# A change to a kernel

A Trainium2 kernel in raw Bass for eight cores. Each change is traced through the code before it is run; then its result is given, and at the end why.

## The kernel

This version passes the check below. Parts that the changes do not touch are left out, as marked.

~~~python
import numpy as np
from contextlib import ExitStack
import concourse.bass as bass
import concourse.mybir as mybir
from concourse.bass_utils import run_bass_kernel_spmd
F32 = mybir.dt.float32
BF16 = mybir.dt.bfloat16
F8 = mybir.dt.float8e4
AF = mybir.ActivationFunctionType
ALU = mybir.AluOpType
AX = mybir.AxisListType
D = 1024
# ... lines 13 to 15 left out
INNER = 4096
MAGIC = 12582912.0
PERM = [2 * (m % 4) + m // 4 for m in range(8)]
def build_nc(seq_len=4096):
    NTT = seq_len // 128
    NG = NTT // 2
    nc = bass.Bass("TRN2", target_bir_lowering=False)
    x_d = nc.dram_tensor("x", [seq_len, D], F32, kind="ExternalInput").ap()
# ... lines 24 to 28 left out
    alog_d = nc.dram_tensor("alog", [1, NH], F32, kind="ExternalInput").ap()
    nw_d = nc.dram_tensor("nw", [1, DV], F32, kind="ExternalInput").ap()
    wout_d = nc.dram_tensor("wout", [D, D], F32, kind="ExternalInput").ap()
    wg_d = nc.dram_tensor("wg", [INNER, D], F32, kind="ExternalInput").ap()
    wu_d = nc.dram_tensor("wu", [INNER, D], F32, kind="ExternalInput").ap()
# ... lines 34 to 39 stand in the diff
    def sbt(name, shape, dt):
        return es.enter_context(nc.sbuf_tensor(name, shape, dt))
    def pst(name, shape, dt):
        return es.enter_context(nc.psum_tensor(name, shape, dt))
# ... lines 44 to 58 left out
    s_xr = [sem("x_residual0"), sem("x_residual1")]
# ... lines 60 to 82 left out
    s_sb = sem("state_bf16")
    s_sf = sem("state_f32")
# ... lines 85 to 90 left out
    s_ss = sem("o_meansq")
# ... lines 92 to 95 left out
    s_lv = sem("x1_stats")
# ... lines 97 to 112 stand in the diff
    s_xqm = sem("xq_transposed")
# ... lines 114 to 127 left out
    s_pst = sem("p_rstd")
# ... lines 129 to 134 stand in the diff
    Gb = Gp[:].bitcast(BF16)
# ... lines 136 to 139 left out
    pmisc = Gp[:, 512:1024]
    pbbf = pbig.bitcast(BF16)
    esA = ExitStack()
    def sA(name, shape, dt):
# ... lines 144 to 159 stand in the diff
    strict = sA("strict", [128, 64], F32)
# ... lines 161 to 177 left out
    EX = sA("EX", [128, 2 * 96], F32)
# ... lines 179 to 184 stand in the diff
    Mt = sA("Mt", [128, 2 * 1024], BF16)
# ... lines 186 to 193 left out
    Pn = sA("Pn", [128, 1024], BF16)
# ... lines 195 to 203 stand in the diff
    hnfm = sA("hnfm", [128, 1024], BF16)
# ... lines 205 to 210 stand in the diff
        return esB.enter_context(nc.sbuf_tensor(name, shape, dt))
# ... lines 212 to 229 stand in the diff
    xqfm = sB("xqfm", [128, 2 * 1024], BF16)
    sil = sB("sil", [128, 2 * 512], F32)
    h2 = sB("h2", [128, 4096], F32)
    hmx = sB("hmx", [128, 8], F32)
    hq = sB("hq", [128, 4096], BF16)
# ... lines 235 to 245 left out
    def has_item(t):
        return 0 <= item(t, 0)[0] < NG
    def has_tile(t):
        return 0 <= t < NTT
    def has_ba(t):
# ... lines 251 to 262 stand in the diff
    unit_at = {}
# ... lines 264 to 266 left out
    def gbank(u):
        b = unit_at[u][0]
        return Gp[:, b * 512:(b + 1) * 512]
    def gbank_bf(u):
        b = unit_at[u][0]
        return Gb[:, b * 1024:(b + 1) * 1024]
    def wait_filled(e, u):
        b, n = unit_at[u]
        e.wait_ge(s_gm[b], n + 1)
    def wait_emptied(e, u):
        b, n = unit_at[u]
        e.wait_ge(s_ge[b], n + 1)
    def wait_bank_free(e, u):
        b, n = unit_at[u]
        if n >= 1:
            e.wait_ge(s_ge[b], n)
    def filled(u):
        return s_gm[unit_at[u][0]]
    def emptied(u):
        return s_ge[unit_at[u][0]]
    def stream(t, k):
        return 4 * (t + 3) + k
    def rows(b):
        return slice(b * 64, b * 64 + 64)
# ... lines 291 to 301 left out
    def head(buf, p, b, base=0):
        return buf[rows(b), base + p * 64: base + (p + 1) * 64]
    def heads(ap, n):
        return ap.rearrange("p (h c) -> p h c", h=n)
    def tt16(buf, tau, base, par):
        o = ((tau // 2) % 2) * par + base + (tau % 2) * 16
# ... lines 308 to 310 left out
        return EX[:, o:o + 8]
# ... lines 312 to 330 stand in the diff
            return wqkv_d[r * 128:(r + 1) * 128, :]
# ... lines 332 to 351 left out
    def sync_setup(e):
# ... lines 353 to 356 left out
        for oc in range(16):
# ... lines 358 to 363 stand in the diff
            e.wait_ge(s_xb[tau % 2], 16 * (tau // 2 + 1))
            if tau // 2 >= 2:
                wait_filled(e, ("qkv", 2 * (tau // 2) - 6, 3))
# ... lines 367 to 382 stand in the diff
            if p >= 1:
                wait_filled(e, ("OUT", p - 1, 1))
# ... lines 385 to 415 stand in the diff
                p = t - 2
                e.wait_ge(s_po, p + 1)
                e.dma_start(out=out_d[p * 128:(p + 1) * 128, :], in_=ot[p % 2][:]).then_inc(s_out[p % 2], 16)
        e.wait_ge(s_out[0], 16 * (NTT // 2))
        e.wait_ge(s_out[1], 16 * (NTT // 2))
    def pool_setup(e):
        e.memset(identB[:], 0.0)
        e.drain()
        e.affine_select(out=identB[:], in_=identB[:], compare_op=ALU.not_equal, fill=1.0, base=0,
                        pattern=[[-1, 128]], channel_multiplier=1)
        e.drain().then_inc(s_gc, 1)
        pool_xload(e, 0)
        pool_xload(e, 1)
# ... lines 429 to 442 stand in the diff
        e.drain()
        e.memset(onesA[64:128, :], 0.0)
# ... lines 445 to 456 stand in the diff
        e.memset(TI[0:64, 64:128], 0.0)
        e.drain()
        e.tensor_tensor(out=strict[:], in0=tri[:], in1=I64[:], op=ALU.subtract)
        e.drain().then_inc(s_gc, 1)
# ... lines 461 to 466 left out
    def pool_halo(e, t, k):
        g, m = item(t, k)
        if has_item(t):
            wait_filled(e, ("conv", t, k))
# ... lines 471 to 475 left out
    def pool_xload(e, tau):
        if has_tile(tau):
            if tau >= 2:
# ... lines 479 to 484 stand in the diff
        e.wait_ge(s_o, p + 1)
        wait_emptied(e, ("z", p, 1))
        e.tensor_tensor(out=OW[:], in0=OW[:], in1=zs[:, (p % 4) * 1024:(p % 4 + 1) * 1024],
                        op=ALU.mult).then_inc(s_og, 1)
    def pool_y0(e, tau):
        if not has_tile(tau):
            return
        if tau == 0:
            e.wait_ge(s_wtm, 33)
        e.wait_ge(s_lt, 2 * tau + 2)
        e.wait_ge(s_pw, 2 * tau)
        e.tensor_tensor(out=NYh[:, :, 64:128], in0=bc_tri(I64[:]), in1=heads(N0[:], 16),
                        op=ALU.subtract).then_inc(s_y0, 1)
    def pool_slot(e, t):
# ... lines 499 to 501 left out
        if has_tile(t):
            wait_emptied(e, ("kvk", t, 0))
# ... lines 504 to 507 left out
            e.tensor_tensor(out=KL[:].rearrange("p (j r c) -> p j r c", j=8, r=2), in0=kv, in1=lam,
                            op=ALU.mult).then_inc(s_kl, 1)
            e.wait_ge(s_ku, 2 * t)
            e.wait_ge(s_wb, t // 2 + 1)
# ... lines 512 to 518 stand in the diff
                wait_emptied(e, ("E", t + 1, h))
                e.tensor_tensor(out=Eb[:, h * 512:(h + 1) * 512], in0=Eb[:, h * 512:(h + 1) * 512],
                                in1=btri[:, h * 512:(h + 1) * 512], op=ALU.mult).then_inc(s_eb, 1)
        if has_stexp(t):
# ... lines 523 to 525 left out
            e.tensor_tensor(out=wb[:, (g % 2) * 32:(g % 2) * 32 + 32], in0=EX[:, (g % 2) * 96 + 32:(g % 2) * 96 + 64],
                            in1=beta[:, (g % 2) * 32:(g % 2) * 32 + 32], op=ALU.mult).then_inc(s_wb, 1)
        pool_halo(e, t, 0)
# ... lines 529 to 534 stand in the diff
            e.tensor_scalar(out=zn[:], in0=zz[:], scalar1=0.0, scalar2=-2.0, op0=ALU.max, op1=ALU.mult)
            e.tensor_scalar(out=rl[:], in0=zz[:], scalar1=0.0, scalar2=None, op0=ALU.max)
# ... lines 537 to 546 stand in the diff
            e.tensor_tensor(out=bP[:], in0=rl[:], in1=bL[:], op=ALU.add)
            e.drain()
            e.tensor_tensor(out=gs.rearrange("p (a h) -> p a h", a=2), in0=bP[:].rearrange("p (a h) -> p a h", a=2),
                            in1=negexpA[:].unsqueeze(1).broadcast_to([128, 2, 16]), op=ALU.mult).then_inc(s_gv, 1)
            e.wait_ge(s_bb, g + 1)
            e.drain()
# ... lines 553 to 559 stand in the diff
            q = (t - 1) % 2
            e.tensor_tensor(out=lnv1[:, 4 + q:5 + q], in0=lnv1[:, 2 + q:3 + q], in1=negh[:, 0:1], op=ALU.pow)
# ... lines 562 to 567 stand in the diff
            return
# ... lines 569 to 574 stand in the diff
                        op=ALU.mult).then_inc(s_gt, 1)
# ... lines 576 to 627 left out
    def u_z(e, tau, zc):
        u = ("z", tau, zc)
        if u not in unit_at:
            return
        wait_bank_free(e, u)
        e.wait_ge(s_xf[tau % 2], 128 * (tau // 2 + 1))
        for ic in range(8):
            r = e.matmul(gbank(u), lhsT=xf(tau, ic), rhs=wzT[:, ic * D + zc * 512: ic * D + (zc + 1) * 512],
                         start=(ic == 0), stop=(ic == 7))
        r.then_inc(filled(u), 1)
# ... lines 638 to 671 left out
        e.matmul(gbank(u), lhsT=TG[:], rhs=gtri[:, h * 512:(h + 1) * 512], start=True,
                 stop=True).then_inc(filled(u), 1)
# ... lines 674 to 694 left out
    def u_QK(e, tau, hf):
# ... lines 696 to 709 left out
        r.then_inc(filled(u), 1)
    def u_NT(e, tau):
# ... lines 712 to 716 left out
        for p in range(16):
            for b in range(2):
# ... lines 719 to 724 stand in the diff
            return
        wait_bank_free(e, u)
        e.wait_ge(s_hnf, 128 * (tau + 1))
        for m in range(8):
            r = e.matmul(gbank(u), lhsT=hnfm[:, m * 128:(m + 1) * 128],
                         rhs=woutT[:, m * D + oc2 * 512: m * D + (oc2 + 1) * 512], start=(m == 0), stop=(m == 7))
        r.then_inc(filled(u), 1)
# ... lines 732 to 771 left out
    def pe_PW(e, t, hf):
        if not has_tile(t):
            return
        e.wait_ge(s_rd[hf], 6 * t + 6)
        if hf == 0:
            e.wait_ge(s_kl, t + 1)
            wait_emptied(e, ("kvv", t, 0))
        for s in range(8):
            p = 8 * hf + s
            for b in range(2):
                e.matmul(Fp[rows(hf), b * 512 + s * 64: b * 512 + (s + 1) * 64], lhsT=head(KL, p, b),
                         rhs=NY[rows(b), p * 128 + 64:(p + 1) * 128], start=True, stop=True)
        for s in range(8):
            p = 8 * hf + s
            for b in range(2):
                r = e.matmul(Fp[rows(b), (4 + hf) * 512 + s * 64:(4 + hf) * 512 + (s + 1) * 64],
                             lhsT=NY[rows(b), p * 128 + 64:(p + 1) * 128], rhs=head(vtm, p, b), start=True, stop=True)
        r.then_inc(s_pw, 1)
    def pe_PS(e, t, b):
        if not has_tile(t):
            return
        e.wait_ge(s_pn, t + 1)
        e.wait_ge(s_sb, 2 * t + b)
        for s in range(8):
            for hf in range(2):
                r = e.matmul(Fp[rows(b), (2 + hf) * 512 + s * 64:(2 + hf) * 512 + (s + 1) * 64],
                             lhsT=Pn[rows(hf), b * 512 + s * 64: b * 512 + (s + 1) * 64],
                             rhs=Sb[rows(hf), s * 64:(s + 1) * 64], start=True, stop=True)
        r.then_inc(s_ps, 1)
        for blk in range(4):
            for hf in range(2):
                r = e.matmul(Fp[rows(b), hf * 512 + blk * 128: hf * 512 + (blk + 1) * 128],
                             lhsT=qkv_ch(t, blk)[rows(hf), b * 64:(b + 1) * 64],
                             rhs=Sb[rows(hf), blk * 128:(blk + 1) * 128], start=True, stop=True)
        r.then_inc(s_qs, 1)
    def pe_KU(e, t, b):
        if not has_tile(t):
            return
        e.wait_ge(s_kb, t + 1)
        e.wait_ge(s_wv, 2 * t + b + 1)
        for hf in range(2):
            e.wait_ge(s_u, 4 * t + 2 * b + hf + 1)
            for s in range(8):
                p = 8 * hf + s
                r = e.matmul(Fp[rows(hf), (4 + b) * 512 + s * 64:(4 + b) * 512 + (s + 1) * 64],
                             lhsT=head(KB, p, b), rhs=head(Ut, p, b), start=True, stop=True)
        r.then_inc(s_ku, 1)
    def pe_MU(e, t):
        if not has_tile(t):
            return
        wait_emptied(e, ("QK", t, 0))
        wait_emptied(e, ("QK", t, 1))
# ... lines 824 to 829 left out
    def pe_slot(e, t):
# ... lines 831 to 834 left out
# ... lines 835 to 843 stand in the diff
        u_ba(e, t)
        u_z(e, t + 3, 0)
        pe_round(e, t, 4, 1)
# ... lines 847 to 869 stand in the diff
        pe_MU(e, t)
    def pe_phase1(e):
# ... lines 872 to 877 left out
        for t in range(T0, TN):
            if t == -1:
                pe_weights(e, 25, 33)
            if t == 0:
# ... lines 882 to 904 stand in the diff
        if t >= 1:
            e.wait_ge(s_hqf, 4 * (t - 1))
        for ic in range(8):
            r = e.transpose(TB[0][:, ic * 128:(ic + 1) * 128], in_=xq[:, ic * 128:(ic + 1) * 128], identity=identB[:])
        r.then_inc(s_xqm, 1)
    def pe_ht(e, t, q):
# ... lines 911 to 913 left out
        elif q == 0:
            e.wait_ge(s_xqf, min(t + 2, NTT))
        else:
            e.wait_ge(s_hqf, 4 * t)
        for i in range(8):
            kk = 8 * q + i
            r = e.transpose(TB[q % 2][:, i * 128:(i + 1) * 128], in_=hq[:, kk * 128:(kk + 1) * 128],
                            identity=identB[:])
        r.then_inc(s_hqm, 1)
    def pe_gu(e, t, cc):
# ... lines 924 to 936 left out
        for ic in range(8):
            r = e.matmul(psu, lhsT=xqfm[:, xb + ic * 128: xb + (ic + 1) * 128],
                         rhs=wu8[:, ic * INNER + cc * 512: ic * INNER + (cc + 1) * 512],
                         start=(ic == 0), stop=(ic == 7))
# ... lines 941 to 946 stand in the diff
            for oc in range(2):
                r = e.matmul(psolA if oc == 0 else psolB, lhsT=hqfm[:, kk * 128:(kk + 1) * 128],
                             rhs=wd8[:, kk * 1024 + oc * 512: kk * 1024 + (oc + 1) * 512],
# ... lines 950 to 956 stand in the diff
# ... lines 957 to 1027 left out
    def v_W(e, t, hf):
# ... lines 1029 to 1031 left out
        e.tensor_copy(out=OW[:, hf * 512:(hf + 1) * 512], in_=Fbank(4 + hf)).then_inc(s_wv, 1)
    def v_U(e, t, b):
# ... lines 1034 to 1037 left out
        for hf in range(2):
            e.tensor_tensor(out=Ut[rows(b), hf * 512:(hf + 1) * 512], in0=Fp[rows(b), (2 + hf) * 512:(3 + hf) * 512],
                            in1=OW[rows(b), hf * 512:(hf + 1) * 512], op=ALU.add).then_inc(s_u, 1)
    def v_S(e, t, b):
        if not has_tile(t):
# ... lines 1043 to 1050 stand in the diff
        e.wait_ge(s_qs, 2 * t + 2)
        e.wait_ge(s_u, 4 * t + 4)
        e.tensor_tensor(out=heads(OW[:], 16), in0=heads(Fbank(0, 2), 16),
                        in1=tt16(EX, t, 0, 96).unsqueeze(2).broadcast_to([128, 16, 64]),
                        op=ALU.mult).then_inc(s_t1, 1)
    def v_O(e, t):
# ... lines 1057 to 1060 left out
        e.tensor_tensor(out=OW[:], in0=Fbank(2, 2), in1=OW[:], op=ALU.add).then_inc(s_o, 1)
# ... lines 1062 to 1076 left out
    def v_OUT(e, p, oc2):
        u = ("OUT", p, oc2)
        if u not in unit_at:
            return
        xt = x1t[:, (p % 2) * 1024 + oc2 * 512:(p % 2) * 1024 + (oc2 + 1) * 512]
        wait_filled(e, u)
        e.wait_ge(s_xr[p % 2], 16 * (p // 2 + 1))
        e.tensor_tensor(out=xt, in0=gbank(u), in1=xt, op=ALU.add).then_inc(emptied(u), 1)
    def v_bn(e, p, oc2):
        u = ("OUT", p, oc2)
        if u not in unit_at:
            return
        xt = x1t[:, (p % 2) * 1024 + oc2 * 512:(p % 2) * 1024 + (oc2 + 1) * 512]
        wait_emptied(e, u)
        e.bn_stats(out=bst1[:, oc2 * 6:(oc2 + 1) * 6], in_=xt).then_inc(s_st, 1)
# ... lines 1092 to 1101 left out
    def v_ba(e, t):
# ... lines 1103 to 1109 left out
        e.tensor_scalar(out=bX[:, 32:64].rearrange("p (a h) -> p a h", a=2), in0=ps[:, :, 0, :], scalar1=-1.0,
                        scalar2=87.0, op0=ALU.mult, op1=ALU.min).then_inc(emptied(u), 1)
    def v_beta(e, t):
        if not has_ba(t):
            return
        g = t // 2 + 1
        e.wait_ge(s_bl, g + 1)
# ... lines 1117 to 1135 stand in the diff
        v_QK(e, t + 1, 1)
        v_round(e, t, 6, 1)
# ... lines 1138 to 1151 stand in the diff
    def v_phase1(e):
        v_setup(e)
        e.wait_ge(s_gc, 2)
        for t in range(T0, TN):
# ... lines 1156 to 1189 stand in the diff
        if t >= 2:
            e.wait_ge(s_sil, 8 * (t - 1))
        e.drain()
        e.tensor_reduce(out=xsc[:, 0:1], in_=src[:], axis=AX.X, op=ALU.max, apply_absolute_value=True)
        e.drain()
        e.tensor_scalar(out=xsc[:, 1:2], in0=xsc[:, 0:1], scalar1=1e-5, scalar2=1.0 / 127.0, op0=ALU.max, op1=ALU.mult)
        e.drain()
        e.reciprocal(out=xsc[:, 2:3], in_=xsc[:, 1:2])
        e.tensor_mul(out=xsc[:, 4 + 2 * (t % 2):5 + 2 * (t % 2)], in0=xsc[:, 1:2], in1=srep[:, 0:1])
        e.tensor_mul(out=xsc[:, 5 + 2 * (t % 2):6 + 2 * (t % 2)], in0=xsc[:, 1:2], in1=srep[:, 1:2])
        e.drain()
        e.tensor_scalar(out=xqy[:], in0=src[:], scalar1=xsc[:, 2:3], scalar2=MAGIC, op0=ALU.mult,
                        op1=ALU.add).then_inc(s_xqy, 1)
# ... lines 1203 to 1225 left out
        e.reciprocal(out=hsc[:, 2:3], in_=hsc[:, 1:2]).then_inc(s_sc, 1)
# ... lines 1227 to 1233 left out
    def v_post(e, p):
# ... lines 1235 to 1241 left out
        e.scalar_tensor_tensor(out=o[:, 512:1024], in0=psolB, scalar=hsc[:, 4 + p % 2:5 + p % 2],
                               in1=x1g[p % 3][:, 512:1024], op0=ALU.mult, op1=ALU.add).then_inc(s_pr, 1)
# ... lines 1244 to 1246 left out
        e.drain()
        e.bn_aggr(out=lnv[:, 0:2], in_=bst[:])
        e.drain()
        e.tensor_copy(out=lnv[:, 6 + p % 2:7 + p % 2], in_=lnv[:, 0:1])
        e.tensor_scalar(out=lnv[:, 2 + p % 2:3 + p % 2], in0=lnv[:, 1:2], scalar1=1e-5, scalar2=None,
                        op0=ALU.add).then_inc(s_pv, 1)
    def v_norm(e, p):
        o = ot[p % 2]
        e.wait_ge(s_pst, p + 1)
# ... lines 1256 to 1262 stand in the diff
                v_h(e, t, cc)
                if cc == 1 and t >= 2:
                    v_norm(e, t - 2)
                if cc == 3 and t + 1 < NTT:
# ... lines 1267 to 1298 left out
    def a_conv(e, t, k):
        u = ("conv", t, k)
        if u not in unit_at:
            return
        g, m = item(t, k)
        wait_filled(e, u)
        o = (g % 2) * 4096 + 2 * m * 256
        e.activation(out=qkvs[:, o:o + 512], in_=gbank(u), func=AF.Silu).then_inc(emptied(u), 1)
# ... lines 1307 to 1331 left out
    def a_kvv(e, tau):
# ... lines 1333 to 1337 left out
        e.activation(out=vtm[:], in_=gbank_bf(u), func=AF.Identity).then_inc(emptied(u), 1)
    def a_NT(e, tau):
# ... lines 1340 to 1343 left out
        e.activation(out=Nt0[:], in_=gbank_bf(u), func=AF.Identity).then_inc(emptied(u), 1)
    def a_sq(e, p):
        if not has_tile(p):
# ... lines 1347 to 1352 stand in the diff
            return
        e.wait_ge(s_bx, t // 2 + 2)
        e.activation(out=bE[:], in_=bX[:], func=AF.Exp)
        e.drain()
        e.activation(out=bL[:], in_=bE[:, 0:32], func=AF.Ln, bias=onecol[:, 0:1]).then_inc(s_bl, 1)
    def a_st(e, t):
# ... lines 1359 to 1362 left out
        e.activation(out=EXr[:], in_=gbank(u)[:, 0:96], func=AF.Identity).then_inc(emptied(u), 1)
    def a_stexp(e, t):
# ... lines 1365 to 1367 left out
        wait_emptied(e, ("st", t - 1, 0))
# ... lines 1369 to 1372 left out
    def a_ln(e, p):
        if not has_tile(p):
            return
        q = p % 2
# ... lines 1377 to 1382 stand in the diff
        e.wait_ge(s_pw, 2 * t + 2)
        e.activation(out=Pn[:], in_=Fbank(0, 2), func=AF.Identity, scale=-1.0).then_inc(s_pn, 1)
# ... lines 1385 to 1390 stand in the diff
# ... lines 1391 to 1393 left out
        a_conv(e, t, 0)
        a_round(e, t, 3, 0)
        a_kvk(e, t + 1)
# ... lines 1397 to 1416 stand in the diff
    def s_phase1(e):
        s_setup(e)
        e.wait_ge(s_vset, 1)
        for t in range(T0, TN):
# ... lines 1421 to 1438 stand in the diff
    def a_ht(e, t, q):
        e.wait_ge(s_hqm, 4 * t + q + 1)
        e.activation(out=hqfm[:, q * 1024:(q + 1) * 1024], in_=TB[q % 2], func=AF.Copy).then_inc(s_hqf, 1)
    def s_ffn(e):
        a_xt(e, 0)
        for t in range(NTT):
            for cc in range(8):
# ... lines 1446 to 1450 left out
                e.activation(out=sil[:, (cc % 2) * 512:(cc % 2) * 512 + 512], in_=psg, func=AF.Silu,
                             scale=xsc[:, 4 + 2 * (t % 2):5 + 2 * (t % 2)]).then_inc(s_sil, 1)
# ... lines 1453 to 1457 left out
            for q in range(4):
                e.activation(out=h2[:, q * 1024:(q + 1) * 1024], in_=h2[:, q * 1024:(q + 1) * 1024], func=AF.Identity,
                             scale=hsc[:, 2:3], bias=mgc[:, 0:1]).then_inc(s_ya, 1)
        for q in range(4):
            a_ht(e, NTT - 1, q)
    with es:
        with nc.Block() as blk:
# ... lines 1465 to 1471 stand in the diff
                pool_setup(e)
                pool_phase1(e)
                pool_ffn(e)
# ... lines 1475 to 1491 stand in the diff
    return [2 * PERM[p // 2] + p % 2 for p in range(NH)]
# ... lines 1493 to 1523 left out
~~~

## The check

Each version is built for the chip and then run in the instruction-level simulator with its race detector on. The run must end, and the outputs must be finite and agree with the reference within bounds. A version can fail by a data race, a semaphore race, a deadlock, NaN or inf, wrong values, a read of memory that it has not written, or a refusal by the build. The simulator fills memory that was never written with NaN and refuses most reads of bytes that still belong to an earlier tile.

## Change 1, to the kernel above

~~~diff
--- before.py
+++ after.py
@@ -34,6 +34,7 @@
     wd_d = nc.dram_tensor("wd", [D, INNER], F32, kind="ExternalInput").ap()
     out_d = nc.dram_tensor("out", [seq_len, D], F32, kind="ExternalOutput").ap()
     x1_d = nc.dram_tensor("x1s", [seq_len, D], F32, kind="Internal").ap()
+    w8_d = nc.dram_tensor("w8s", [128, 3 * 8 * INNER], F8, kind="Internal").ap()
     es = ExitStack()
     def sem(name):
         return es.enter_context(nc.semaphore(name))
@@ -97,16 +98,15 @@
     s_lr = sem("x1_rstd")
     s_x1v = sem("x1_normed")
     s_x1s = [sem("x1_stored0"), sem("x1_stored1")]
-    s_amq = [sem("am_ld0"), sem("am_ld1"), sem("am_ld2")]
-    s_ams = sem("am_abs")
-    s_amv = sem("am_rowsum")
-    s_amt = sem("am_total_mm")
-    s_srep = sem("v_srep")
-    s_twq = [sem("tw_ld0"), sem("tw_ld1"), sem("tw_ld2")]
-    s_twa = sem("tw_low")
-    s_tw = sem("tw_tern")
-    s_twm = sem("tw_transposed")
-    s_twc = sem("tw_copied")
+    s_wla = [sem("abs_ld0"), sem("abs_ld1")]
+    s_wab = sem("abs_sum")
+    s_wrs = sem("abs_rowsum")
+    s_wsc = sem("w_scale")
+    s_wlb = [sem("tern_ld0"), sem("tern_ld1")]
+    s_wrd = sem("w_rounded")
+    s_wtp = sem("w_clipped")
+    s_w8s = [sem("codes_stored0"), sem("codes_stored1")]
+    s_w8l = [sem("gate_codes"), sem("up_codes"), sem("down_codes")]
     s_x1 = [sem("x1_ld0"), sem("x1_ld1"), sem("x1_ld2")]
     s_xqy = sem("v_xq_scaled")
     s_xq = sem("v_xq")
@@ -129,6 +129,9 @@
     s_po = sem("v_out")
     s_out = [sem("out_stored0"), sem("out_stored1")]
     identB = sbt("identB", [128, 128], BF16)
+    srep = sbt("srep", [128, 8], F32)
+    mgc = sbt("mgc", [128, 1], F32)
+    mhalf = sbt("mhalf", [128, 1], F32)
     Fp = pst("Fp", [128, 3072], F32)
     Gp = pst("Gp", [128, 1024], F32)
     Fb = Fp[:].bitcast(BF16)
@@ -144,16 +147,15 @@
         return esA.enter_context(nc.sbuf_tensor(name, shape, dt))
     wqkvT = sA("wqkvT", [128, 8 * CONV], BF16)
     wzT = sA("wzT", [128, 8 * D], BF16)
+    diag = sA("diag", [128, 64 * 128], BF16)
     woutT = sA("woutT", [128, 8 * D], BF16)
     wbaT = sA("wbaT", [128, 8 * 32], BF16)
-    diag = sA("diag", [128, 64 * 128], BF16)
     convw_sb = sA("convw_sb", [128, 64], F32)
     dtb_rep = sA("dtb_rep", [128, NH], F32)
     negexpA = sA("negexpA", [128, NH], F32)
     nwcol = sA("nwcol", [128, 1], F32)
     onecol = sA("onecol", [128, 1], F32)
     negh = sA("negh", [128, NH], F32)
-    Umat = sA("Umat", [128, 128], F32)
     TI = sA("TI", [128, 128], F32)
     TG = sA("TG", [128, 128], F32)
     tri = sA("tri", [128, 64], F32)
@@ -179,6 +181,8 @@
     EXr = sA("EXr", [128, 96], F32)
     wb = sA("wb", [128, 2 * 32], F32)
     gtri = sA("gtri", [128, 1024], F32)
+    Umat = gtri[:, 0:128]
+    sqs = gtri
     btri = sA("btri", [128, 1024], BF16)
     Eb = sA("Eb", [128, 1024], BF16)
     KKs = sA("KKs", [128, 2 * 256], BF16)
@@ -195,9 +199,7 @@
     OW = sA("OW", [128, 1024], F32)
     Ut = sA("Ut", [128, 1024], BF16)
     Sf = sA("Sf", [128, 512], F32)
-    Sg = sA("Sg", [128, 512], F32)
     Sb = sA("Sb", [128, 512], BF16)
-    sqs = sA("sqs", [128, 1024], F32)
     ssm = sA("ssm", [128, 32], F32)
     rsm = sA("rsm", [128, 16], F32)
     hn = sA("hn", [128, 1024], BF16)
@@ -205,6 +207,12 @@
     x1t = sA("x1t", [128, 2 * 1024], F32)
     bst1 = sA("bst1", [128, 12], F32)
     lnv1 = sA("lnv1", [128, 10], F32)
+    ones = sA("ones", [128, 128], F32)
+    sgs = sA("sgs", [128, 100], F32)
+    wsa = [sA("wsa%d" % i, [128, 1024], F32) for i in range(2)]
+    wsb = [sA("wsb%d" % i, [128, 1024], F32) for i in range(2)]
+    tern = [sA("tern%d" % i, [128, 1024], BF16) for i in range(2)]
+    w8o = [sA("w8o%d" % i, [128, 1024], F8) for i in range(2)]
     esA.close()
     esB = ExitStack()
     def sB(name, shape, dt):
@@ -212,18 +220,6 @@
     wg8 = sB("wg8", [128, 8 * INNER], F8)
     wu8 = sB("wu8", [128, 8 * INNER], F8)
     wd8 = sB("wd8", [128, 32 * D], F8)
-    sgs = sB("sgs", [128, 32], F32)
-    srep = sB("srep", [128, 16], F32)
-    ones = sB("ones", [128, 128], F32)
-    mgc = sB("mgc", [128, 1], F32)
-    mhalf = sB("mhalf", [128, 1], F32)
-    esW = ExitStack()
-    def sW(name, shape, dt):
-        return esW.enter_context(nc.sbuf_tensor(name, shape, dt))
-    wst = [sW("wst%d" % i, [128, 4096], F32) for i in range(3)]
-    wlo = sW("wlo", [128, 4096], BF16)
-    wtn = [sW("wtn%d" % i, [128, 4096], BF16) for i in range(2)]
-    esW.close()
     x1g = [sB("x1g%d" % i, [128, 1024], F32) for i in range(3)]
     xqy = sB("xqy", [128, 1024], F32)
     xq = sB("xq", [128, 1024], BF16)
@@ -251,12 +247,26 @@
         return t % 2 == 0 and 0 <= t // 2 + 1 < NG
     def has_stexp(t):
         return t % 2 == 1 and 0 <= (t + 1) // 2 < NG
+    NA0 = -2
+    NT0 = 6
+    def abs_blocks(t, i, lag):
+        n = (t - NA0) * 5 + i - lag
+        return [n] if 0 <= n < 96 else []
+    def tern_blocks(t, q, lag):
+        n = (t - NT0) * 4 + q - lag
+        return [n] if 0 <= n < 96 else []
+    def tot_at(t):
+        return [m for m in range(3) if t == NA0 + (32 * m + 31) // 5 + 1]
     def unit_order(t):
-        seq = [("qkv", t, 0), ("E", t + 1, 0), ("E", t + 1, 1), ("conv", t, 0), ("kvk", t + 1, 0), ("qkv", t, 1),
-               ("ba", t, 0), ("z", t + 3, 0), ("qkv", t, 2), ("conv", t, 1), ("QK", t + 1, 0), ("QK", t + 1, 1),
-               ("conv", t, 2), ("z", t + 3, 1), ("qkv", t, 3), ("OUT", t - 1, 0), ("NT", t + 1, 0), ("OUT", t - 1, 1),
+        tw = [[("TW", n, 0) for n in tern_blocks(t, q, 2)] for q in range(4)]
+        seq = [("qkv", t, 0), ("E", t + 1, 0), ("E", t + 1, 1)] + [("tot", m, 0) for m in tot_at(t)] + [
+               ("conv", t, 0), ("kvk", t + 1, 0)] + tw[0] + [("qkv", t, 1),
+               ("ba", t, 0), ("z", t + 3, 0), ("qkv", t, 2), ("conv", t, 1)] + tw[1] + [
+               ("QK", t + 1, 0), ("QK", t + 1, 1), ("z", t + 3, 1), ("conv", t, 2)] + tw[2] + [
+               ("qkv", t, 3), ("NT", t + 1, 0)] + tw[3] + [("OUT", t - 1, 0), ("OUT", t - 1, 1),
                ("st", t, 0), ("conv", t, 3), ("kvv", t + 1, 0)]
-        ok = {"qkv": has_item, "conv": has_item, "ba": has_ba, "st": has_ba}
+        ok = {"qkv": has_item, "conv": has_item, "ba": has_ba, "st": has_ba,
+              "tot": lambda m: True, "TW": lambda n: True}
         return [u for u in seq if (ok[u[0]](u[1]) if u[0] in ok else has_tile(u[1]))]
     T0 = -6
     TN = NTT + 2
@@ -312,19 +322,6 @@
     def Fbank(k, n=1):
         return Fp[:, k * 512:(k + n) * 512]
     NYh = NY[:].rearrange("p (h c) -> p h c", h=16)
-    def w_src(n):
-        r = n % 8
-        if n < 16:
-            wv = wg_d if n < 8 else wu_d
-            return wv[r * 512:(r + 1) * 512, :].rearrange("(a p) b -> p a b", p=128)
-        return wd_d[r * 128:(r + 1) * 128, :].rearrange("p (a b) -> p a b", a=4)
-    def w_dst(n, q):
-        r = n % 8
-        if n < 16:
-            wv = wg8 if n < 8 else wu8
-            row = (r * 4 + q) * 128
-            return wv[:].rearrange("p (i o) -> p i o", i=8)[:, :, row:row + 128]
-        return wd8[:].rearrange("p (k o) -> p k o", k=32)[:, 8 * q:8 * q + 8, r * 128:(r + 1) * 128]
     def w1_rows(n):
         if n < 16:
             r = n if n < 8 else 8 + PERM[n - 8]
@@ -358,6 +355,30 @@
             r = oc if oc < 8 else 8 + PERM[oc - 8]
             e.dma_start(out=convw_sb[:, oc * 4:(oc + 1) * 4],
                         in_=convw_d[r * 128:(r + 1) * 128, :]).then_inc(s_cw, 16)
+    def w_rows(n):
+        m, r = divmod(n, 32)
+        if m < 2:
+            return (wg_d if m == 0 else wu_d)[r * 128:(r + 1) * 128, :]
+        return wd_d[(r // 4) * 128:(r // 4 + 1) * 128, (r % 4) * 1024:(r % 4 + 1) * 1024]
+    def w8_rows(n):
+        m, r = divmod(n, 32)
+        v = w8_d[:, m * 32768:(m + 1) * 32768]
+        if m < 2:
+            return v.rearrange("p (i o) -> p i o", i=8)[:, :, r * 128:(r + 1) * 128]
+        return v.rearrange("p (k o) -> p k o", k=32)[:, 8 * (r % 4):8 * (r % 4) + 8, (r // 4) * 128:(r // 4 + 1) * 128]
+    def sync_wabs(e, t, i):
+        for n in abs_blocks(t, i, -1):
+            if n >= 2:
+                e.wait_ge(s_wab, n - 1)
+            e.dma_start(out=wsa[n % 2][:], in_=w_rows(n)).then_inc(s_wla[n % 2], 16)
+    def sync_wtern(e, t, q):
+        for n in tern_blocks(t, q, -1):
+            if n >= 2:
+                e.wait_ge(s_wtp, n - 1)
+            e.dma_start(out=wsb[n % 2][:], in_=w_rows(n)).then_inc(s_wlb[n % 2], 16)
+        for n in tern_blocks(t, q, 3):
+            wait_emptied(e, ("TW", n, 0))
+            e.dma_start(out=w8_rows(n), in_=w8o[n % 2][:].rearrange("p (i o) -> p i o", i=8)).then_inc(s_w8s[n % 2], 16)
     def sync_slot(e, t):
         tau = t + 5
         if has_tile(tau):
@@ -367,16 +388,9 @@
             for ic in range(8):
                 e.dma_start(out=xf(tau, ic), in_=xbst[:, (tau % 2) * 1024 + ic * 128:(tau % 2) * 1024 + (ic + 1) * 128],
                             transpose=True).then_inc(s_xf[tau % 2], 16)
-        p = t - 2
-        if has_tile(p):
-            e.wait_ge(s_x1v, p + 1)
-            e.dma_start(out=x1_d[p * 128:(p + 1) * 128, :],
-                        in_=x1t[:, (p % 2) * 1024:(p % 2 + 1) * 1024]).then_inc(s_x1s[p % 2], 16)
-        if has_tile(t):
-            if t >= 2:
-                e.wait_ge(s_x1s[t % 2], 16 * (t // 2))
-            e.dma_start(out=x1t[:, (t % 2) * 1024:(t % 2 + 1) * 1024],
-                        in_=x_d[t * 128:(t + 1) * 128, :]).then_inc(s_xr[t % 2], 16)
+        sync_wabs(e, t, 0)
+        sync_wtern(e, t, 0)
+        sync_wabs(e, t, 1)
         p = t - 1
         if has_tile(p):
             e.wait_ge(s_hn, p + 1)
@@ -385,31 +399,45 @@
             for ic in range(8):
                 e.dma_start(out=hnfm[:, ic * 128:(ic + 1) * 128], in_=hn[:, ic * 128:(ic + 1) * 128],
                             transpose=True).then_inc(s_hnf, 16)
+        sync_wtern(e, t, 1)
+        sync_wabs(e, t, 2)
+        p = t - 2
+        if has_tile(p):
+            e.wait_ge(s_x1v, p + 1)
+            e.dma_start(out=x1_d[p * 128:(p + 1) * 128, :],
+                        in_=x1t[:, (p % 2) * 1024:(p % 2 + 1) * 1024]).then_inc(s_x1s[p % 2], 16)
+        sync_wtern(e, t, 2)
+        sync_wabs(e, t, 3)
+        if has_tile(t):
+            if t >= 2:
+                e.wait_ge(s_x1s[t % 2], 16 * (t // 2))
+            e.dma_start(out=x1t[:, (t % 2) * 1024:(t % 2 + 1) * 1024],
+                        in_=x_d[t * 128:(t + 1) * 128, :]).then_inc(s_xr[t % 2], 16)
+        sync_wtern(e, t, 3)
+        sync_wabs(e, t, 4)
+        if t == NTT - 2:
+            wait_filled(e, ("conv", NTT - 4, 3))
+            for m in range(2):
+                for k in range(2):
+                    e.wait_ge(s_w8s[k], 256 * (m + 1))
+                e.dma_start(out=(wg8 if m == 0 else wu8)[:], in_=w8_d[:, m * 32768:(m + 1) * 32768]).then_inc(s_w8l[m], 16)
     def sync_phase1(e):
         sync_setup(e)
         for t in range(T0, TN):
             sync_slot(e, t)
-    def sync_ffn_weights(e):
-        e.wait_ge(s_x1s[0], 16 * (NTT // 2))
-        e.wait_ge(s_x1s[1], 16 * (NTT // 2))
-        for n in range(24):
-            if n >= 3:
-                e.wait_ge(s_ams, n - 2)
-            e.dma_start(out=wst[n % 3][:].rearrange("p (a b) -> p a b", a=4), in_=w_src(n)).then_inc(s_amq[n % 3], 16)
-        for n in range(24):
-            e.wait_ge(s_ams, 22 + min(2, n))
-            if n >= 3:
-                e.wait_ge(s_tw, n - 2)
-            e.dma_start(out=wst[n % 3][:].rearrange("p (a b) -> p a b", a=4), in_=w_src(n)).then_inc(s_twq[n % 3], 16)
     def sync_x1g(e, t):
         if t >= 3:
             e.wait_ge(s_pr, t - 2)
         e.dma_start(out=x1g[t % 3][:], in_=x1_d[t * 128:(t + 1) * 128, :]).then_inc(s_x1[t % 3], 16)
     def sync_ffn(e):
-        e.wait_ge(s_twm, 96)
+        e.wait_ge(s_x1s[0], 16 * (NTT // 2))
+        e.wait_ge(s_x1s[1], 16 * (NTT // 2))
         for t in range(NTT + 2):
             if t == 0:
                 sync_x1g(e, 0)
+                for k in range(2):
+                    e.wait_ge(s_w8s[k], 768)
+                e.dma_start(out=wd8[:], in_=w8_d[:, 65536:98304]).then_inc(s_w8l[2], 16)
             if t + 1 < NTT:
                 sync_x1g(e, t + 1)
             if t >= 2:
@@ -429,14 +457,17 @@
         for n in range(8):
             w = 32 if n == 16 else 128
             e.dma_start(out=qkvs[0:w, n * 1024:(n + 1) * 1024], in_=w1_rows(n)).then_inc(s_stg[n], 16)
-        e.memset(Umat[:], 1.0)
+        e.memset(Umat, 1.0)
         e.memset(TG[:], 1.0)
         e.memset(onesA[:], 1.0)
         e.memset(onesB[:], 1.0)
         e.memset(negh[:], -0.5)
+        e.memset(mhalf[:], -0.5)
+        e.memset(mgc[:], MAGIC)
+        e.memset(ones[:], 1.0)
         e.memset(Sf[:], 0.0)
         e.drain()
-        e.affine_select(out=Umat[:], in_=Umat[:], compare_op=ALU.is_ge, fill=0.0, base=0,
+        e.affine_select(out=Umat, in_=Umat, compare_op=ALU.is_ge, fill=0.0, base=0,
                         pattern=[[1, 128]], channel_multiplier=-1)
         e.affine_select(out=TG[:], in_=TG[:], compare_op=ALU.is_gt, fill=0.0, base=0,
                         pattern=[[-1, 128]], channel_multiplier=1)
@@ -445,12 +476,12 @@
         e.drain()
         e.memset(onesB[0:64, :], 0.0)
         e.drain()
-        e.tensor_copy(out=TI[:], in_=Umat[:])
+        e.tensor_copy(out=TI[:], in_=Umat)
         e.drain()
         e.memset(TG[64:128, 0:64], 0.0)
         e.drain()
         for b in range(2):
-            e.tensor_copy(out=tri[rows(b), :], in_=Umat[rows(b), rows(b)])
+            e.tensor_copy(out=tri[rows(b), :], in_=gtri[rows(b), rows(b)])
             e.drain()
             e.tensor_copy(out=I64[rows(b), :], in_=identB[rows(b), rows(b)])
             e.drain()
@@ -479,6 +510,13 @@
                 e.wait_ge(s_xf[tau % 2], 128 * (tau // 2))
             e.dma_start(out=xbst[:, (tau % 2) * 1024:(tau % 2 + 1) * 1024],
                         in_=x_d[tau * 128:(tau + 1) * 128, :]).then_inc(s_xb[tau % 2], 16)
+    def pool_wclip(e, t, q):
+        for n in tern_blocks(t, q, 1):
+            e.wait_ge(s_wrd, n + 1)
+            if n >= 2:
+                wait_filled(e, ("TW", n - 2, 0))
+            e.tensor_scalar(out=tern[n % 2][:], in0=wsb[n % 2][:], scalar1=-MAGIC, scalar2=1.0, op0=ALU.add,
+                            op1=ALU.min).then_inc(s_wtp, 1)
     def pool_gate(e, p):
         if not has_tile(p):
             return
@@ -512,7 +550,7 @@
             e.tensor_tensor(out=KB[:].rearrange("p (j r c) -> p j r c", j=8, r=2), in0=kv, in1=wbv,
                             op=ALU.mult).then_inc(s_kb, 1)
             e.wait_ge(s_sf, 2 * t)
-            e.tensor_tensor(out=heads(Sg[:], 8), in0=heads(Sf[:], 8),
+            e.tensor_tensor(out=heads(Sf[:], 8), in0=heads(Sf[:], 8),
                             in1=gam(t, 0).unsqueeze(2).broadcast_to([128, 8, 64]), op=ALU.mult).then_inc(s_sg, 1)
         if has_tile(t + 1):
             for h in range(2):
@@ -529,6 +567,7 @@
         if has_tile(t - 1):
             e.wait_ge(s_ss, t)
             e.tensor_tensor(out=rsm[:], in0=ssm[:, 16:32], in1=negh[:], op=ALU.pow).then_inc(s_rs, 1)
+        pool_wclip(e, t, 0)
         if has_ba(t):
             g = t // 2 + 1
             wait_emptied(e, ("ba", t, 0))
@@ -537,10 +576,12 @@
             e.drain()
             e.tensor_tensor(out=bX[:, 0:32], in0=zz[:], in1=zn[:], op=ALU.add).then_inc(s_bx, 1)
         pool_halo(e, t, 1)
+        pool_wclip(e, t, 1)
         if not has_ba(t):
             pool_tri(e, t + 2)
+        pool_y0(e, t + 1)
         pool_halo(e, t, 2)
-        pool_y0(e, t + 1)
+        pool_wclip(e, t, 2)
         if has_ba(t):
             gs = gv[:, (g % 2) * 32:(g % 2) * 32 + 32]
             e.wait_ge(s_bl, g + 1)
@@ -553,7 +594,7 @@
             pool_tri(e, t + 2)
         if has_tile(t):
             e.wait_ge(s_sf, 2 * t + 1)
-            e.tensor_tensor(out=heads(Sg[:], 8), in0=heads(Sf[:], 8),
+            e.tensor_tensor(out=heads(Sf[:], 8), in0=heads(Sf[:], 8),
                             in1=gam(t, 1).unsqueeze(2).broadcast_to([128, 8, 64]), op=ALU.mult).then_inc(s_sg, 1)
         if has_tile(t - 1):
             e.wait_ge(s_lv, t)
@@ -562,6 +603,7 @@
             e.drain()
             e.tensor_tensor(out=lnv1[:, 8 + q:9 + q], in0=lnv1[:, 6 + q:7 + q], in1=lnv1[:, 4 + q:5 + q],
                             op=ALU.mult).then_inc(s_lr, 1)
+        pool_wclip(e, t, 3)
         pool_halo(e, t, 3)
     def pool_tri(e, tau):
         if not has_tile(tau):
@@ -569,6 +611,8 @@
         if tau >= 1:
             wait_filled(e, ("E", tau - 1, 1))
             e.wait_ge(s_eb, 2 * tau)
+        if tau >= 3:
+            e.wait_ge(s_ss, tau - 2)
         e.tensor_tensor(out=heads(btri[:], 16), in0=bc_heads(tt16(beta, tau, 0, 32)), in1=bc_tri(tri[:]),
                         op=ALU.mult)
         e.tensor_tensor(out=heads(gtri[:], 16), in0=bc_heads(tt16(gv, tau, 0, 32)), in1=bc_tri(tri[:]),
@@ -719,6 +763,21 @@
                 r = e.transpose(gbank_bf(u)[rows(b), p * 64:(p + 1) * 64], in_=head(N0, p, b),
                                 identity=identB[rows(b), rows(b)])
         r.then_inc(filled(u), 1)
+    def u_TW(e, t, q):
+        for n in tern_blocks(t, q, 2):
+            u = ("TW", n, 0)
+            wait_bank_free(e, u)
+            e.wait_ge(s_wtp, n + 1)
+            for i in range(8):
+                r = e.transpose(gbank_bf(u)[:, i * 128:(i + 1) * 128], in_=tern[n % 2][:, i * 128:(i + 1) * 128],
+                                identity=identB[:])
+            r.then_inc(filled(u), 1)
+    def u_tot(e, t):
+        for m in tot_at(t):
+            u = ("tot", m, 0)
+            wait_bank_free(e, u)
+            e.wait_ge(s_wrs, m + 1)
+            e.matmul(gbank(u)[:, 0:1], lhsT=ones[:], rhs=sgs[:, 96 + m:97 + m], start=True, stop=True).then_inc(filled(u), 1)
     def u_OUT(e, tau, oc2):
         u = ("OUT", tau, oc2)
         if u not in unit_at:
@@ -835,9 +894,11 @@
         pe_round(e, t, 2, 0)
         u_E(e, t + 1, 1)
         pe_round(e, t, 2, 1)
+        u_tot(e, t)
         u_conv(e, t, 0)
         pe_round(e, t, 3, 0)
         u_kvk(e, t + 1)
+        u_TW(e, t, 0)
         pe_round(e, t, 3, 1)
         u_qkv(e, t, 1)
         pe_round(e, t, 4, 0)
@@ -847,23 +908,26 @@
         u_qkv(e, t, 2)
         pe_round(e, t, 5, 0)
         u_conv(e, t, 1)
+        u_TW(e, t, 1)
         pe_round(e, t, 5, 1)
         u_QK(e, t + 1, 0)
         pe_round(e, t, 6, 0)
         u_QK(e, t + 1, 1)
         pe_round(e, t, 6, 1)
+        u_z(e, t + 3, 1)
+        pe_PW(e, t, 0)
+        pe_PW(e, t, 1)
         u_conv(e, t, 2)
-        pe_PW(e, t, 0)
-        u_z(e, t + 3, 1)
-        pe_PW(e, t, 1)
+        u_TW(e, t, 2)
+        pe_PS(e, t, 0)
         u_qkv(e, t, 3)
-        pe_PS(e, t, 0)
-        u_OUT(e, t - 1, 0)
         pe_KU(e, t, 0)
         u_NT(e, t + 1)
+        u_TW(e, t, 3)
         pe_PS(e, t, 1)
+        u_OUT(e, t - 1, 0)
+        pe_KU(e, t, 1)
         u_OUT(e, t - 1, 1)
-        pe_KU(e, t, 1)
         u_st(e, t)
         u_conv(e, t, 3)
         u_kvv(e, t + 1)
@@ -882,23 +946,6 @@
                 e.wait_ge(s_wta, 17)
                 e.wait_ge(s_wtv, 16)
             pe_slot(e, t)
-    def pe_ffn_weights(e):
-        e.wait_ge(s_x1s[0], 16 * (NTT // 2))
-        e.wait_ge(s_x1s[1], 16 * (NTT // 2))
-        e.wait_ge(s_amv, 1)
-        e.matmul(pmisc[:, 0:3], lhsT=ones[:], rhs=sgs[:, 24:27], start=True, stop=True).then_inc(s_amt, 1)
-        e.wait_ge(s_srep, 1)
-        for n in range(24):
-            e.wait_ge(s_tw, n + 1)
-            for q in range(4):
-                f = 4 * n + q
-                if f >= 4:
-                    e.wait_ge(s_twc, f - 3)
-                for i in range(8):
-                    r = e.transpose(pbbf[:, q * 1024 + i * 128: q * 1024 + (i + 1) * 128],
-                                    in_=wtn[n % 2][:, q * 1024 + i * 128: q * 1024 + (i + 1) * 128],
-                                    identity=identB[:])
-                r.then_inc(s_twm, 1)
     TB = [psolC.bitcast(BF16), pmisc.bitcast(BF16)]
     def pe_xt(e, t):
         e.wait_ge(s_xq, t + 1)
@@ -941,6 +988,8 @@
         r.then_inc(s_up, 1)
     def pe_down(e, t):
         e.wait_ge(s_pr, t)
+        if t == 0:
+            e.wait_ge(s_w8l[2], 16)
         for kk in range(32):
             if kk % 8 == 0:
                 e.wait_ge(s_hqf, 4 * t + kk // 8 + 1)
@@ -950,7 +999,8 @@
                              start=(kk == 0), stop=(kk == 31))
         r.then_inc(s_dn, 1)
     def pe_ffn(e):
-        e.wait_ge(s_twc, 96)
+        e.wait_ge(s_w8l[0], 16)
+        e.wait_ge(s_w8l[1], 16)
         pe_xt(e, 0)
         for t in range(NTT):
             e.wait_ge(s_xqf, t + 1)
@@ -1043,8 +1093,8 @@
             return
         e.wait_ge(s_ku, 2 * t + b + 1)
         e.wait_ge(s_sg, 2 * t + b + 1)
-        e.tensor_tensor(out=Sb[:], in0=Fbank(4 + b), in1=Sg[:], op=ALU.add).then_inc(s_sb, 1)
-        e.tensor_tensor(out=Sf[:], in0=Fbank(4 + b), in1=Sg[:], op=ALU.add).then_inc(s_sf, 1)
+        e.tensor_tensor(out=Sb[:], in0=Fbank(4 + b), in1=Sf[:], op=ALU.add).then_inc(s_sb, 1)
+        e.tensor_tensor(out=Sf[:], in0=Fbank(4 + b), in1=Sf[:], op=ALU.add).then_inc(s_sf, 1)
     def v_t1(e, t):
         if not has_tile(t):
             return
@@ -1117,19 +1167,44 @@
         e.tensor_scalar(out=bE[:, 32:64], in0=bE[:, 32:64], scalar1=1.0, scalar2=None, op0=ALU.add)
         e.drain()
         e.reciprocal(out=beta[:, (g % 2) * 32:(g % 2) * 32 + 32], in_=bE[:, 32:64]).then_inc(s_bb, 1)
+    def v_TW(e, t, q):
+        for n in tern_blocks(t, q, 2):
+            u = ("TW", n, 0)
+            wait_filled(e, u)
+            if n >= 2:
+                e.wait_ge(s_w8s[n % 2], 16 * (n // 2))
+            e.tensor_scalar(out=w8o[n % 2][:], in0=gbank_bf(u), scalar1=-1.0, scalar2=None,
+                            op0=ALU.max, saturate=False).then_inc(emptied(u), 1)
+    def v_rowsum(e, t):
+        for m in tot_at(t):
+            e.wait_ge(s_wab, 32 * (m + 1))
+            e.tensor_reduce(out=sgs[:, 96 + m:97 + m], in_=sgs[:, 32 * m:32 * m + 32], axis=AX.X,
+                            op=ALU.add).then_inc(s_wrs, 1)
+    def v_tot(e, t):
+        for m in tot_at(t):
+            u = ("tot", m, 0)
+            wait_filled(e, u)
+            e.tensor_scalar(out=srep[:, m:m + 1], in0=gbank(u)[:, 0:1], scalar1=1.0 / (INNER * D), scalar2=1e-5,
+                            op0=ALU.mult, op1=ALU.max).then_inc(emptied(u), 1)
+            wait_emptied(e, u)
+            e.reciprocal(out=srep[:, 4 + m:5 + m], in_=srep[:, m:m + 1]).then_inc(s_wsc, 1)
     def v_slot(e, t):
         v_round(e, t, 1, 0)
+        v_rowsum(e, t)
         v_round(e, t, 1, 1)
         v_round(e, t, 2, 0)
         v_round(e, t, 2, 1)
+        v_tot(e, t)
         v_round(e, t, 3, 0)
         v_meansq(e, t - 1)
+        v_TW(e, t, 0)
         v_round(e, t, 3, 1)
         v_round(e, t, 4, 0)
         v_ba(e, t)
         v_hn(e, t - 1)
         v_round(e, t, 4, 1)
         v_round(e, t, 5, 0)
+        v_TW(e, t, 1)
         v_round(e, t, 5, 1)
         v_QK(e, t + 1, 0)
         v_round(e, t, 6, 0)
@@ -1138,14 +1213,16 @@
         v_W(e, t, 0)
         v_beta(e, t)
         v_W(e, t, 1)
+        v_TW(e, t, 2)
         v_U(e, t, 0)
-        v_OUT(e, t - 1, 0)
         v_S(e, t, 0)
-        v_bn(e, t - 1, 0)
+        v_TW(e, t, 3)
         v_U(e, t, 1)
         v_t1(e, t)
+        v_OUT(e, t - 1, 0)
+        v_S(e, t, 1)
         v_OUT(e, t - 1, 1)
-        v_S(e, t, 1)
+        v_bn(e, t - 1, 0)
         v_bn(e, t - 1, 1)
         v_stats(e, t - 1)
         v_O(e, t)
@@ -1156,34 +1233,6 @@
             if t == -1:
                 v_wout(e)
             v_slot(e, t)
-    def v_ffn_weights(e):
-        e.wait_ge(s_x1s[0], 16 * (NTT // 2))
-        e.wait_ge(s_x1s[1], 16 * (NTT // 2))
-        e.memset(ones[:], 1.0)
-        e.memset(mgc[:], MAGIC)
-        e.memset(mhalf[:], -0.5)
-        e.wait_ge(s_ams, 24)
-        e.tensor_reduce(out=sgs[:, 24:27], in_=sgs[:, 0:24].rearrange("p (w n) -> p w n", w=3),
-                        axis=AX.X, op=ALU.add).then_inc(s_amv, 1)
-        e.wait_ge(s_amt, 1)
-        e.tensor_scalar(out=srep[:, 0:3], in0=pmisc[:, 0:3], scalar1=1.0 / (INNER * D), scalar2=1e-5,
-                        op0=ALU.mult, op1=ALU.max)
-        e.drain()
-        e.tensor_scalar(out=srep[:, 3:6], in0=srep[:, 0:3], scalar1=0.5, scalar2=None, op0=ALU.mult)
-        e.tensor_scalar(out=srep[:, 6:9], in0=srep[:, 0:3], scalar1=-0.5, scalar2=None,
-                        op0=ALU.mult).then_inc(s_srep, 1)
-        e.wait_ge(s_srep, 1)
-        for n in range(24):
-            m = n // 8
-            e.wait_ge(s_twq[n % 3], 16 * (n // 3 + 1))
-            e.wait_ge(s_tw, n)
-            e.tensor_scalar(out=wlo[:], in0=wst[n % 3][:], scalar1=srep[:, 6 + m:7 + m], scalar2=None,
-                            op0=ALU.is_lt).then_inc(s_twa, 1)
-            e.wait_ge(s_twa, n + 1)
-            if n >= 2:
-                e.wait_ge(s_twm, 4 * (n - 1))
-            e.scalar_tensor_tensor(out=wtn[n % 2][:], in0=wst[n % 3][:], scalar=srep[:, 3 + m:4 + m], in1=wlo[:],
-                                   op0=ALU.is_gt, op1=ALU.subtract).then_inc(s_tw, 1)
     def v_xquant(e, t):
         src = x1g[t % 3]
         e.wait_ge(s_x1[t % 3], 16 * (t // 3 + 1))
@@ -1256,7 +1305,6 @@
         e.tensor_scalar(out=o[:], in0=o[:], scalar1=lnv[:, 6 + p % 2:7 + p % 2], scalar2=lnv[:, 4 + p % 2:5 + p % 2],
                         op0=ALU.subtract, op1=ALU.mult).then_inc(s_po, 1)
     def v_ffn(e):
-        e.wait_ge(s_twm, 96)
         v_xquant(e, 0)
         for t in range(NTT):
             for cc in range(8):
@@ -1347,6 +1395,8 @@
             return
         e.wait_ge(s_og, p + 1)
         e.wait_ge(s_ss, p)
+        if has_tile(p + 2):
+            wait_filled(e, ("E", p + 2, 1))
         e.activation(out=sqs[:], in_=OW[:], func=AF.Square).then_inc(s_sq, 1)
     def a_ba(e, t):
         if not has_ba(t):
@@ -1377,6 +1427,17 @@
         e.wait_ge(s_lr, p + 1)
         e.activation(out=x1t[:, q * 1024:(q + 1) * 1024], in_=x1t[:, q * 1024:(q + 1) * 1024], func=AF.Identity,
                      scale=lnv1[:, 4 + q:5 + q], bias=lnv1[:, 8 + q:9 + q]).then_inc(s_x1v, 1)
+    def a_abs(e, t, i):
+        for n in abs_blocks(t, i, 0):
+            e.wait_ge(s_wla[n % 2], 16 * (n // 2 + 1))
+            e.activation(out=wsa[n % 2][:], in_=wsa[n % 2][:], func=AF.Abs, accum_out=sgs[:, n:n + 1]).then_inc(s_wab, 1)
+    def a_wround(e, t, q):
+        for n in tern_blocks(t, q, 0):
+            m = n // 32
+            e.wait_ge(s_wlb[n % 2], 16 * (n // 2 + 1))
+            e.wait_ge(s_wsc, m + 1)
+            e.activation(out=wsb[n % 2][:], in_=wsb[n % 2][:], func=AF.Identity, scale=srep[:, 4 + m:5 + m],
+                         bias=mgc[:, 0:1]).then_inc(s_wrd, 1)
     def a_P(e, t):
         if not has_tile(t):
             return
@@ -1385,6 +1446,7 @@
     def s_slot(e, t):
         a_round(e, t, 1, 0)
         a_qkv(e, t, 0)
+        a_abs(e, t, 0)
         a_round(e, t, 1, 1)
         a_stexp(e, t)
         a_E(e, t + 1, 0)
@@ -1397,20 +1459,28 @@
         a_sq(e, t - 1)
         a_round(e, t, 3, 1)
         a_qkv(e, t, 1)
-        a_ln(e, t - 2)
+        a_wround(e, t, 0)
         a_round(e, t, 4, 0)
         a_z(e, t + 3, 0)
+        a_abs(e, t, 1)
         a_round(e, t, 4, 1)
         a_qkv(e, t, 2)
+        a_wround(e, t, 1)
         a_round(e, t, 5, 0)
         a_conv(e, t, 1)
+        a_abs(e, t, 2)
         a_round(e, t, 5, 1)
         a_ba(e, t)
-        a_conv(e, t, 2)
+        a_wround(e, t, 2)
         a_z(e, t + 3, 1)
         a_P(e, t)
+        a_conv(e, t, 2)
         a_qkv(e, t, 3)
         a_NT(e, t + 1)
+        a_abs(e, t, 3)
+        a_ln(e, t - 2)
+        a_wround(e, t, 3)
+        a_abs(e, t, 4)
         a_st(e, t)
         a_conv(e, t, 3)
         a_kvv(e, t + 1)
@@ -1421,18 +1491,6 @@
             if t == -1:
                 s_wout(e)
             s_slot(e, t)
-    def s_ffn_weights(e):
-        e.wait_ge(s_x1s[0], 16 * (NTT // 2))
-        e.wait_ge(s_x1s[1], 16 * (NTT // 2))
-        for n in range(24):
-            e.wait_ge(s_amq[n % 3], 16 * (n // 3 + 1))
-            e.wait_ge(s_ams, n)
-            e.activation(out=wtn[0][:], in_=wst[n % 3][:], func=AF.Abs, accum_out=sgs[:, n:n + 1]).then_inc(s_ams, 1)
-        for n in range(24):
-            for q in range(4):
-                e.wait_ge(s_twm, 4 * n + q + 1)
-                e.activation(out=w_dst(n, q), in_=pbbf[:, q * 1024:(q + 1) * 1024].rearrange("p (i o) -> p i o", i=8),
-                             func=AF.Copy, saturate=False).then_inc(s_twc, 1)
     def a_xt(e, t):
         e.wait_ge(s_xqm, t + 1)
         e.activation(out=xqfm[:, (t % 2) * 1024:(t % 2) * 1024 + 1024], in_=TB[0], func=AF.Copy).then_inc(s_xqf, 1)
@@ -1465,7 +1523,6 @@
             @blk.sync
             def _(e):
                 sync_phase1(e)
-                sync_ffn_weights(e)
                 sync_ffn(e)
             @blk.gpsimd
             def _(e):
@@ -1475,17 +1532,14 @@
             @blk.vector
             def _(e):
                 v_phase1(e)
-                v_ffn_weights(e)
                 v_ffn(e)
             @blk.scalar
             def _(e):
                 s_phase1(e)
-                s_ffn_weights(e)
                 s_ffn(e)
             @blk.tensor
             def _(e):
                 pe_phase1(e)
-                pe_ffn_weights(e)
                 pe_ffn(e)
     return nc
 def heads_order():
~~~

### Trace

1. Hunks in order.
- New DRAM `w8_d`. New semaphores `s_wla`, `s_wab`, `s_wrs`, `s_wsc`, `s_wlb`, `s_wrd`, `s_wtp`, `s_w8s`, `s_w8l`; the old `s_am*` and `s_tw*` go.
- `srep`, `mgc`, `mhalf` become permanent; `diag` moves before `woutT`; `Umat` and `sqs` become views of `gtri`; `Sg` goes; `ones`, `sgs`, `wsa`, `wsb`, `tern`, `w8o` join phase 1.
- `unit_order` gains `tot` and `TW`, and moves `z`, `NT` and `OUT`.
- Sync: block loads, code stores, early `wg8`/`wu8` loads, `wd8` in the FFN.
- Pool: constants, `pool_wclip`, `Sf` scaled in place, an extra `s_ss` wait in `pool_tri`, `pool_y0` moved.
- PE: `u_TW`, `u_tot`, reordering. Vector: `v_TW`, `v_rowsum`, `v_tot`, `v_S` on `Sf`. Act: `a_abs`, `a_wround`, an extra wait in `a_sq`. All `*_ffn_weights` go.

2. Do PE order and bank numbering agree? `unit_order` gives qkv0, E0, E1, tot, conv0, kvk, TW0, qkv1, ba, z0, qkv2, conv1, TW1, QK0, QK1, z1, conv2, TW2, qkv3, NT, TW3, OUT0, OUT1, st, conv3, kvv. `pe_slot` issues exactly that. They agree.

3. Abs pass. Load n = (t+2)*5+i+1 begins with n=0 at t=-3, i=4; Act uses n=0 at t=-2, i=0; n=95 falls at t=17. Load n waits `s_wab >= n-1`, so block n-2 has left the buffer. Act waits `16 * (n // 2 + 1)`, one load in flight per semaphore. `tot_at` gives t=5, 11, 18, while blocks 31, 63, 95 run at t=4, 10, 17. `sgs` columns 32m to 32m+31 are written before `s_wab` reaches 32(m+1). Closed.

4. Scale. `v_tot` writes `srep[m]`, waits on its own `emptied`, then takes the reciprocal into `srep[4+m]`. `a_wround` waits `s_wsc >= m+1`; its blocks 0, 32, 64 start at t=6, 14, 22, after the totals. `v_xquant` still reads columns 0 and 1 as means. `ones` and `mgc` come from Pool setup, and the vector `s_gc` wait precedes `s_wrs` and `s_wsc`.

5. Ternary chain: load lag -1, round 0, clip 1, transpose and max 2, store 3. At t=6, q=0 the round takes block 0; q=1 clips it; q=2 transposes it; q=3 stores it. `tern` reuse waits `TW` n-2 filled; `w8o` reuse waits `16 * (n // 2)`, so two stores of one parity never overlap and `s_w8s` counts are unambiguous. The last store, block 95, is issued at t=30, q=2. Each parity has 48 stores, 768. Values: round(w/s), min 1, max -1, exact in bf16 and fp8.

6. Layout. Transpose chunk i puts w[r, 128i+p] at partition p. `w8_rows` places it at i*4096 + r for gate and up, and at k = 8(r%4)+i, o = 128(r//4) for down. `pe_gu` and `pe_down` index so. Right.

7. Early load over live weights? `wg8` and `wu8` take 65,536 bytes; 16 conv blocks of 128 make `wqkvT` 32 KiB, with `wzT` 16 and `diag` 16. The last readers are the units of slot 28, and sync at t=30 waits `("conv", NTT - 4, 3)`, the last of those three on PE. The skill's tensor page says matmuls complete in program order. Closed. `CONV` itself is left out.

8. FFN entry without the old waits. `sync_ffn` waits both `s_x1s` at 256; `v_xquant` waits the `x1g` load, PE waits `s_w8l` and `s_xq`, Act waits `s_xqm`. `wd8` waits 768, and `pe_down` waits `s_w8l[2]`.

9. Deadlock over the new waits at a middle slot, t=10. Act `a_wround(2)`, block 18, needs the sync q=1 load, which needs `s_wtp` 17 (block 16), clipped by Pool q=1 after halo 1; PE conv1 precedes that. `a_wround(3)` needs the q=2 load, behind the `s_x1v` wait; `a_ln(t-2)` stands earlier on Act. `a_abs(4)` is likewise behind `a_ln`. Pool q=2 sits behind `pool_y0`, which needs PW(t), issued before conv2. `TW` 3 takes block 17, from Pool q=2. No cycle appears.

10. `sqs` over `gtri`. E(t+1) reads `gtri` in slot t; `a_sq(t-1)` waits E(p+2,1) filled; `pool_tri(t+2)` waits `s_ss >= t`, after the mean square. The first case is t=1: E(2), `a_sq(0)`, then tri(3) waits `s_ss >= 1`. Last: `a_sq(30)` and `a_sq(31)` follow `a_sq(29)`, which waited E(31). Closed, taking `s_ss` to follow the reduce, whose lines are left out. `Umat` is used only during setup in the printed lines.

11. `Sf` in place. Pool waits `s_sf >= 2t`, scales `Sf`, increments `s_sg`; vector waits `s_sg >= 2t+b+1`. Across engines this alternates properly. Within vector:
`e.tensor_tensor(out=Sb[:], in0=Fbank(4 + b), in1=Sg[:], ...)` becomes a read of `Sf`, and the very next instruction writes `out=Sf[:]`. Formerly the second wrote `Sf` while both read `Sg`, so no hazard existed. Now instruction 2 overwrites bytes that instruction 1 reads, with neither `drain` nor a wait on `s_sb` between them.
Is issue order enough? The skill's vector page says the flush between operations is not a data-visibility fence, and that an unheld next instruction may start earlier. The values would likely survive, since both stream the same addresses forward, but the check has a race detector.
The kernel's own handling of this hazard: `v_t1` waits `s_u >= 4t+4`, vector's own semaphore, before overwriting `OW`, which `v_U` read; `pool_tri` waits `s_eb`, Pool's own, before overwriting `btri`; the removed loop waited `s_tw >= n` before overwriting `wlo`. Each same-engine overwrite after a read is fenced there; this one is not. It occurs first at t=0, b=0.

12. Remaining. `v_TW` reads bf16 PSUM and writes fp8 SBUF, legal for vector; whether its `saturate=False` is accepted is not shown. The space total cannot be formed; growth is about 16 KiB in phase 1.

13. Weighing: scheduling, counts, layouts and aliases close. The one access without an ordering line is the overwrite of `Sf` in `v_S` right after the `Sb` instruction reads it. It is met on every schedule from tile 0. If the detector takes vector's queue order as enough for an overwrite after a read, the version would pass. The forecast is a data race on `Sf`, with moderate confidence.

Verdict before the run: it fails with a data race (chance of passing: 45 in 100).

### Result

The version passed the check. It also gave the right result on a Trainium2 chip.

## Why change 1 passed

A near version deadlocked:

~~~text
DeadlockException: Deadlock detected!
simulate(): machine quiescent with 5 timeline(s) still parked — deadlock:
  Core 0: ACT waits for SP, SP waits for ACT.
  Core 0: ACT is stuck at I-10182 (EventSemaphore, just before kernel.py:1437): abs_ld1 (Sem180) is 176 and must be >= 192. SP I-210 (DMACopy, kernel.py:377) would add 16, but comes 3 instructions after I-207, where SP is stuck; 36 more instructions would add to it.
  Core 0: SP is stuck at I-207 (EventSemaphore, just before kernel.py:411): x1_normed (Sem176) is 0 and must be >= 1. ACT I-10185 (Activation, kernel.py:1432) would add 1, but comes 3 instructions after I-10182, where ACT is stuck; 31 more instructions would add to it.
[cut]
~~~

From that version to this one:

~~~diff
--- before.py
+++ after.py
@@ -249,17 +249,13 @@
         return t % 2 == 1 and 0 <= (t + 1) // 2 < NG
     NA0 = -2
-    NT0 = 6 if NTT > 8 else 1
-    NAT = 5 if NTT > 8 else 32
-    NTQ = 4 if NTT > 8 else 16
-    def abs_blocks(t, i):
-        per = NAT // 5 if NAT > 5 else 1
-        lo = (t - NA0) * per * 5 + i * per
-        return [n for n in range(lo, lo + per) if t >= NA0 and n < 96]
+    NT0 = 6
+    def abs_blocks(t, i, lag):
+        n = (t - NA0) * 5 + i - lag
+        return [n] if 0 <= n < 96 else []
     def tern_blocks(t, q, lag):
-        per = NTQ // 4
-        lo = (t - NT0) * NTQ + (q - lag) * per
-        return [n for n in range(lo, lo + per) if 0 <= n < 96]
+        n = (t - NT0) * 4 + q - lag
+        return [n] if 0 <= n < 96 else []
     def tot_at(t):
-        return [m for m in range(3) if t == NA0 + (32 * m + 31) // (5 * (NAT // 5 if NAT > 5 else 1)) + 1]
+        return [m for m in range(3) if t == NA0 + (32 * m + 31) // 5 + 1]
     def unit_order(t):
         tw = [[("TW", n, 0) for n in tern_blocks(t, q, 2)] for q in range(4)]
@@ -372,5 +368,5 @@
         return v.rearrange("p (k o) -> p k o", k=32)[:, 8 * (r % 4):8 * (r % 4) + 8, (r // 4) * 128:(r // 4 + 1) * 128]
     def sync_wabs(e, t, i):
-        for n in abs_blocks(t, i):
+        for n in abs_blocks(t, i, -1):
             if n >= 2:
                 e.wait_ge(s_wab, n - 1)
@@ -1433,5 +1429,5 @@
                      scale=lnv1[:, 4 + q:5 + q], bias=lnv1[:, 8 + q:9 + q]).then_inc(s_x1v, 1)
     def a_abs(e, t, i):
-        for n in abs_blocks(t, i):
+        for n in abs_blocks(t, i, 0):
             e.wait_ge(s_wla[n % 2], 16 * (n // 2 + 1))
             e.activation(out=wsa[n % 2][:], in_=wsa[n % 2][:], func=AF.Abs, accum_out=sgs[:, n:n + 1]).then_inc(s_wab, 1)
~~~

The weak spot is where two in-order queues cross. In `sync_slot` the `e.wait_ge(s_x1v, p + 1)` for tile t-2 stands before `sync_wabs(e, t, 3)`. In `s_slot`, `a_abs(e, t, 3)` stands before `a_ln(e, t - 2)`, which raises `s_x1v`. If that abs block's own load were issued by `sync_wabs(e, t, 3)`, each queue would wait for the other.

`abs_blocks(t, i, -1)` on the load side prevents this. Loads run one place ahead of Act. Block 23 is used at t=2, i=3 (4*5+3) but loaded at i=2 (4*5+2+1), before the `s_x1v` wait. Block 24 is loaded at i=3, behind that wait, and used by `a_abs(e, t, 4)`, after `a_ln`.

The near version had no lead. At 32 tiles its other formulas give the same numbers. Act asked for `abs_ld1` >= 192, which is 16*(23//2+1). It held 176, the eleven odd blocks up to 21. The missing DMA came 3 instructions after SP's wait for `x1_normed` >= 1, and the Act instruction that raises it came 3 after Act's wait. That is the printed cycle at t=2. The crossing waits come from the code; the cycle from the message.

The trace in hindsight. Step 11 went wrong. It took `out=Sf[:]`, just after the `Sb` instruction reads `Sf`, for a race. The vector page's measured warning is about read-after-write; this is a write after a read, with both instructions on Vector. The PSUM page calls the VectorE queue strict FIFO, and both instructions stream the same elements forward. The step itself noted that the values would likely survive, then inferred a detector rule from fences placed elsewhere in the kernel. Those fences do not show that the detector requires one here. The check reported nothing and the chip gave the right result.

Step 9 reached the real risk but did not test it. It says "`a_abs(4)` is likewise behind `a_ln`" and passes over `a_abs(e, t, 3)`, the call that stands before `a_ln`. At t=10 that is block 63, loaded at i=2, ahead of the `s_x1v` wait. "No cycle appears" was true, with this case left unchecked. The rest of step 9's block numbers recount correctly.

To carry over. When loads are threaded into an in-order queue that also holds waits on their consumer's engine, check for each consumer call whether its load is issued before such a wait, especially for the last consumer ahead of the instruction that satisfies it. Do not carry the vector page's read-after-write warning over to a pair like the one in `v_S`, where the Vector instruction that overwrites `Sf[:]` itself reads exactly `Sf[:]`, as the Vector instruction before it did.
